# A change to a kernel

A Trainium2 kernel in raw Bass. Each change is traced through the code before it is run; then its result is given, and at the end why.

## The kernel

This version passes the check below. Parts that the changes do not touch are left out, as marked.

~~~python
import concourse.bass as bass
from concourse import mybir
from contextlib import ExitStack
F32, BF16, I32 = mybir.dt.float32, mybir.dt.bfloat16, mybir.dt.int32
ALU = mybir.AluOpType
ACT = mybir.ActivationFunctionType
X = mybir.AxisListType.X
P = 128
def allocators(nc, ctx, stage):
    ctx.enter_context(nc.cleanup_on_exit())
    def sb(name, shape, dtype):
        return ctx.enter_context(nc.sbuf_tensor(f"{stage}_{name}", shape, dtype))
    def ps(name, shape, dtype):
        return ctx.enter_context(nc.psum_tensor(f"{stage}_{name}", shape, dtype))
# ... lines 15 to 22 stand in the diff
        self.TILES = N // P
        self.CHUNKS = 6
        self.W = N // self.CHUNKS
        self.TPC = self.TILES // self.CHUNKS
        self.TURNS = 2 * self.CHUNKS
        HC = self.HC
        self.group_mean, self.identity = group_mean, identity
# ... lines 30 to 48 left out
    def each_image(self, eng, body):
        with eng.Fori(0, self.images // 2 - 1) as pair:
            for i in range(2):
                for c in range(self.CHUNKS):
                    body(pair * 2 + i, i, c, 2)
# ... lines 54 to 56 left out
    def load(self, sp, b, i, image, first=False):
# ... lines 58 to 60 left out
    def transposes(self, pe, b, i, c, first=False):
# ... lines 62 to 64 left out
        for half in range(2):
# ... lines 66 to 68 left out
            for k in range(self.TPC):
                last = nc.tensor.transpose(self.turned[half][0:HC, k * P:(k + 1) * P],
                                           self.x_in[i][:, c * self.TPC + k, half * HC:(half + 1) * HC],
                                           self.identity[:, :])
            last.then_inc(self.tr_full, 1)
    def copies(self, act, b, i, c, read=None, read_count=0):
        if read is not None and c == 0:
            act.wait_ge(read, read_count)
        for half in range(2):
            act.wait_ge(self.tr_full, b * self.TURNS + 2 * c + half + 1)
            self.nc.scalar.copy(self.xn[i][0:self.HC, half, c * self.W:(c + 1) * self.W],
# ... lines 80 to 125 left out
def rope_projections(nc, x, w_qkv, rotation, cos, sin, group_mean, ident, q_parts, k_parts, v_rows, heads, eps):
    images, N, C = x.shape
    HC = C // 2
    D = cos.shape[0]
    d = D // heads
    with ExitStack() as ctx:
        sb, ps, sem = allocators(nc, ctx, "rope")
        identity = sb("identity", [P, P], F32)
# ... lines 134 to 137 left out
        gn = GroupNorm(nc, sb, ps, sem, images, N, C, mean_matrix, identity)
        CH, W, TPC = gn.CHUNKS, gn.W, gn.TPC
# ... lines 140 to 155 left out
        def _(sp):
# ... lines 157 to 161 left out
            def body(b, i, c, following):
# ... lines 163 to 167 left out
                done = parts_out[c % 2]
                sp.dma_start(q_parts[b, 0:3, :, chunk].rearrange("s p n -> p s n"), parts[c % 2][:, 0, :, :]).then_inc(done, 16)
                sp.dma_start(q_parts[b, 3:5, :, chunk].rearrange("s p n -> p s n"), parts[c % 2][:, 0, 0:2, :]).then_inc(done, 16)
                sp.dma_start(k_parts[b, :, :, chunk].rearrange("s p n -> p s n"), parts[c % 2][:, 1, :, :]).then_inc(done, 16)
# ... lines 172 to 189 left out
        def _(pe):
            def body(b, i, c, following):
# ... lines 192 to 203 left out
                for t in range(TPC):
                    at = c * W + t * P
                    nc.tensor.matmul(v_bank[:, t, :], xn[:, 0, at:at + P], w[:, 0, 2, :], start=True, stop=False)
                    done = nc.tensor.matmul(v_bank[:, t, :], xn[0:HC, 1, at:at + P], w[0:HC, 1, 2, :],
                                            start=False, stop=True)
                done.then_inc(v_full, 1)
# ... lines 210 to 216 left out
                for r in range(2):
                    done = nc.tensor.matmul(rot_bank[0:D, r, 0:W], swap[:, :], linear[c % 2][:, r, :], start=True, stop=True)
                done.then_inc(rot_full, 1)
# ... lines 220 to 230 left out
        def _(act):
            def body(b, i, c, following):
                k = b * CH + c
                act.wait_ge(split_done, b * CH + max(c - 1, 0))
                for r in range(2):
                    act.wait_ge(qk_full, k * 2 + r + 1)
                    nc.scalar.copy(linear[c % 2][:, r, :], qk_bank[r][0:D, 0:W]).then_inc(qk_copied, 1)
# ... lines 238 to 254 left out
        def _(dve):
            def body(b, i, c, following):
# ... lines 257 to 265 left out
                nc.vector.tensor_tensor(turned_part[:, :, :], rot_bank[0:D, :, 0:W],
                                        sin_sb[:, chunk].unsqueeze(1).to_broadcast(both), ALU.mult).then_inc(rot_used, 1)
                nc.vector.tensor_tensor(value, value, cos_sb[:, chunk].unsqueeze(1).to_broadcast(both), ALU.mult)
# ... lines 269 to 291 left out
def split_terms(nc, dve, parts, value, rest):
    nc.vector.tensor_copy(parts[0], value)
    dve.drain()
    nc.vector.tensor_tensor(rest, value, parts[0], ALU.subtract)
    dve.drain()
    nc.vector.tensor_copy(parts[1], rest)
    dve.drain()
    return nc.vector.tensor_tensor(parts[2], rest, parts[1], ALU.subtract)
def softmax_heads(nc, q_parts, k_parts, q_runs, k_runs, v_rows, ident, m_rows, out_rows, N, d, scale):
    n_heads = v_rows.shape[0]
    heads = q_parts.shape[2] // d
    K = sum(n for _, n in q_runs) * d
    RUNS = len(q_runs)
    TILES = N // P
    THIRD = N // 3
    QC = THIRD // 2
    VC = THIRD // 4
    STEPS = 3 * TILES
    GROUP = 4
    PIECES = 3
    PT = TILES // PIECES
# ... lines 313 to 321 stand in the diff
        k_piece = [sb(f"k_piece{i}", [K + 3, PT * P], BF16) for i in range(PIECES)]
        v_piece = [sb(f"v_piece{i}", [P, PT, 32], F32) for i in range(PIECES)]
        q_next = [sb(f"q_next{i}", [K, N], BF16) for i in range(2)]
        k_next = [sb(f"k_next{i}", [K, N], BF16) for i in range(2)]
        probs = [sb(f"probs{i}", [P, THIRD], F32) for i in range(4)]
# ... lines 327 to 346 stand in the diff
        block = ctx.enter_context(nc.Block())
        def load_terms(eng, to, parts, runs, h, at, n, loaded):
            row = 0
            for slot, count in runs:
                eng.dma_start(to[row:row + count * d, 0:n],
                              parts[h // heads, slot:slot + count, bass.ds(h % heads * d, d), at:at + n])\
# ... lines 353 to 355 left out
        def _(sp):
            sp.dma_start(identity[:, :], ident).then_inc(ident_in, 16)
            def load_q(h, i):
                load_terms(sp, q_third[i], q_parts, q_runs, h, i * THIRD, THIRD, q_in[i])
            def load_kv(h, i):
                load_terms(sp, k_piece[i], k_parts, k_runs, h, i * PT * P, PT * P, kv_in[i])
                sp.dma_start(v_piece[i][:, :, :], v_rows[h, :, i * PT:(i + 1) * PT, :]).then_inc(kv_in[i], 16)
            def maxes_to_rows(h):
                sp.wait_ge(terms_ready, h + 1)
                sp.dma_start(m_rows[h, :, :].rearrange("t (j c) -> j t c", c=P), max_terms[:, :, :]).then_inc(maxes_out, 16)
            def load_maxes(h, i):
                sp.wait_ge(maxes_out, (h + 1) * 16)
                sp.dma_start(q_third[i][K:K + 3, :], m_rows[h, :, i * THIRD:(i + 1) * THIRD]).then_inc(maxes_in[i], 16)
# ... lines 369 to 374 left out
            with sp.Fori(0, n_heads - 1) as h:
                for i in range(2):
                    sp.wait_ge(scored, h * STEPS + (i + 1) * TILES)
                    load_q(h + 1, i)
                for i in range(PIECES - 1):
                    sp.wait_ge(valued, h * STEPS + 2 * TILES + (i + 1) * PT)
                    load_kv(h + 1, i)
                    if i == 0:
                        maxes_to_rows(h + 1)
                        for third in range(2):
                            load_maxes(h + 1, third)
                sp.wait_ge(scored, (h + 1) * STEPS)
                load_q(h + 1, 2)
                load_maxes(h + 1, 2)
                sp.wait_ge(valued, (h + 1) * STEPS)
                load_kv(h + 1, PIECES - 1)
        @block.gpsimd
        def _(pool):
            def load_next(h, i):
# ... lines 394 to 400 stand in the diff
                    if g == 0:
# ... lines 402 to 416 stand in the diff
                for i in range(2):
                    head(pair * 2 + i, i, 3)
            for following in range(3, -1, -1):
                head(n_heads - 1 - following, 1 - following % 2, following)
# ... lines 421 to 442 stand in the diff
                    pe.wait_ge(maxes_in[third], (h + 1) * 16)
                if third == 0 and t % PT == 0:
# ... lines 445 to 450 stand in the diff
                        last = nc.tensor.matmul(scores[n % 2][32 * g:32 * g + 32, c, 0:QC], k_piece[t // PT][:, at:at + 32],
                                                q_third[third][:, c * QC:(c + 1) * QC], start=True, stop=True)
                last.then_inc(scored, 1)
            def value(h, n):
# ... lines 455 to 463 stand in the diff
            def exponentials(h, i, following):
                done = 0
                def maxima(n):
                    nonlocal done
# ... lines 468 to 486 stand in the diff
                    maxima(2 * n + 1)
                if following:
                    score(h + 1, 0)
                value(h, STEPS - 2)
                value(h, STEPS - 1)
# ... lines 492 to 505 stand in the diff
        def _(dve):
# ... lines 507 to 530 stand in the diff
        def _(act):
# ... lines 532 to 539 stand in the diff
                    if n >= 4:
                        act.wait_ge(valued, h * STEPS + n - 3)
                    else:
# ... lines 543 to 557 stand in the diff
    CH = 6
    W = N // CH
    TPC = W // P
    S = expand.shape[1]
    SW = N // S
    SPC = S // CH
    with ExitStack() as ctx:
        sb, ps, sem = allocators(nc, ctx, "attn_out")
        w = sb("w_out", [D + 1, C], F32)
        copy_rows = sb("copy_rows", [heads * S, S, D], F32)
        rows = [sb(f"rows{i}", [D + 1, N], F32) for i in range(2)]
        totals, inverse = ([sb(f"{n}{i}", [heads * S, SW], F32) for i in range(2)] for n in ("totals", "inverse"))
        residual = [sb(f"residual{i}", [P, TPC, C], F32) for i in range(2)]
        result = [sb(f"result{i}", [P, TPC, C], F32) for i in range(2)]
# ... lines 572 to 581 left out
        def each_image(eng, body):
            with eng.Fori(0, images // 2 - 1) as pair:
                for i in range(2):
                    body(pair * 2 + i, i, True)
# ... lines 586 to 597 left out
        def _(pool):
            for i in range(2):
                nc.gpsimd.memset(rows[i][D:D + 1, :], 1.0).then_inc(ones_row, 1)
                pool.wait_ge(ones_row, i + 1)
            def load_rows(b, i):
                pool.dma_start(totals[i][:, :], head_rows[bass.ds(b * heads, heads), d, :].rearrange("h (s c) -> h s c", s=S)).then_inc(rows_in[i], 16)
                for h in range(heads):
                    pool.dma_start(rows[i][h * d:(h + 1) * d, :], head_rows[b * heads + h, 0:d, :]).then_inc(rows_in[i], 16)
            def image(b, i, following):
                if following:
                    pool.wait_ge(projected, b * CH)
                    pool.nop()
# ... lines 610 to 636 left out
        def _(dve):
# ... lines 638 to 646 left out
            def image(b, i, following):
                for c in range(CH):
                    dve.wait_ge(spread, b * CH + c + 1)
                    part = rows[i][0:D, c * W:(c + 1) * W]
                    nc.vector.tensor_tensor(part, part, spread_bank[c % 2][0:D, 0:W], ALU.mult).then_inc(scaled, 1)
# ... lines 652 to 659 left out
        def _(act):
            with act.Fori(0, images) as b:
                for c in range(CH):
                    act.wait_ge(added, b * CH + c + 1)
                    act.dma_start(tokens(y, b, c), result[c % 2][:, :, :]).then_inc(stored[c % 2], 16)
            for i in range(2):
                act.wait_ge(stored[i], images * (CH // 2) * 16)
def fourier_front(nc, x, w_bias, group_mean, ident, row_dft, y, spectrum, eps):
    images, N, C = x.shape
    HC = C // 2
    TWO, OUT = row_dft.shape
    with ExitStack() as ctx:
        sb, ps, sem = allocators(nc, ctx, "fft_front")
        identity = sb("identity", [P, P], F32)
# ... lines 674 to 676 left out
        gn = GroupNorm(nc, sb, ps, sem, images, N, C, mean_matrix, identity)
        CH, W, TPC = gn.CHUNKS, gn.W, gn.TPC
# ... lines 679 to 682 left out
        result = [sb(f"result{i}", [P, TPC, C], F32) for i in range(2)]
# ... lines 684 to 716 left out
        def _(pe):
            def body(b, i, c, following):
# ... lines 719 to 722 left out
                for n in range(PAIRS):
                    for half in range(2):
                        at = c * W + n * TWO
                        done = nc.tensor.transpose(back_bank[0:TWO, n // 2, (n % 2 * 2 + half) * HC:(n % 2 * 2 + half + 1) * HC],
                                                   xn[0:HC, half, at:at + TWO], identity[0:HC, 0:HC])
                done.then_inc(back_full, 1)
# ... lines 729 to 731 left out
                for t in range(TPC):
                    at = c * W + t * P
                    nc.tensor.matmul(wide_bank[:, t, 0:C], xn[:, 0, at:at + P], w[:, 0, :], start=True, stop=False)
                    done = nc.tensor.matmul(wide_bank[:, t, 0:C], xn[0:HC, 1, at:at + P], w[0:HC, 1, :],
                                            start=False, stop=True)
                done.then_inc(biased, 1)
# ... lines 738 to 803 left out
def fourier_mix(nc, spectrum, column_dft, mix, mix_bias, column_inverse, ident, mixed):
# ... lines 805 to 810 left out
    with ExitStack() as ctx:
        sb, ps, sem = allocators(nc, ctx, "fft_mix")
        identity = sb("identity", [P, P], F32)
# ... lines 814 to 820 left out
        bank = [ps(f"bank{i}", [P, 512], F32) for i in range(4)]
# ... lines 822 to 840 left out
        def _(pe):
            pe.wait_ge(consts_in, 80)
            pe.wait_ge(negated, 1)
            with pe.Fori(0, images) as b:
# ... lines 845 to 881 left out
                for at, width in BACKS:
                    to = take()
                    pe.wait_ge(free, b * USES + 3 * GROUPS + min((at + width - 1) // (2 * C), len(TURNS) - 1) + 1)
# ... lines 885 to 888 left out
        def _(dve):
            dve.wait_ge(consts_in, 80)
            nc.vector.tensor_scalar(weights[:, :, 2, :, :], weights[:, :, 1, :, :], -1.0, None, ALU.mult).then_inc(negated, 1)
# ... lines 892 to 926 left out
def fourier_back(nc, mixed, row_inverse, x, y):
    images, N, C = x.shape
    OUT, TWO = row_inverse.shape
    TILES = N // TWO
    PAIRS = TILES // 2
    PER = 4
    DEEP = 3
    with ExitStack() as ctx:
        sb, ps, sem = allocators(nc, ctx, "fft_back")
        w = sb("row_inverse", [OUT, TWO], F32)
        rows = [sb(f"rows{i}", [OUT, PER, C], F32) for i in range(DEEP)]
        residual = [sb(f"residual{i}", [TWO, PER, C], F32) for i in range(DEEP)]
        result = [sb(f"result{i}", [TWO, PER, C], F32) for i in range(DEEP)]
        bank = [ps(f"bank{i}", [P, 2, 512], F32) for i in range(2)]
# ... lines 941 to 988 left out
    def __init__(self, nc, sb, ps, sem, N, C, identity, turned=None):
        self.nc, self.N, self.C, self.HC = nc, N, C, C // 2
        self.TILES = N // P
        self.CHUNKS = 6
        self.W = N // self.CHUNKS
        self.TPC = self.TILES // self.CHUNKS
        self.identity = identity
# ... lines 996 to 1007 left out
    def load(self, sp, b, image, first=False):
# ... lines 1009 to 1048 left out
def wide_attention(nc, x, w_qk, w_v, w_out, out_bias, ident, y, eps, scale):
    images, N, C = x.shape
    HC = C // 2
    TILES = N // P
    ROWS = N // C
    CHUNKS = [(c, min(512, N - c)) for c in range(0, N, 512)]
    TGROUPS = [(t, min(4, TILES - t)) for t in range(0, TILES, 4)]
    with ExitStack() as ctx:
        sb, ps, sem = allocators(nc, ctx, "wide")
        identity = sb("identity", [P, P], F32)
        wqk, wv = sb("wqk", [HC + 1, 2, 2, 2, P], F32), sb("wv", [HC + 1, 2, C], F32)
        wo, bo = sb("wo", [P, 4, C], F32), sb("bo", [HC, C], F32)
        ring = [ps(f"ring{i}", [P, 512], F32) for i in range(2)]
# ... lines 1062 to 1069 left out
        scores = ps("scores", [P, 5 * 512], F32)
# ... lines 1071 to 1084 left out
        OVER = C - P
# ... lines 1086 to 1119 left out
        def _(pe):
            def projections(b):
                for n in range(USES):
                    pe.wait_ge(proj_free, b * USES + max(n - 3, 0))
                    if n < QK_USES:
                        i, rest = divmod(n, 2 * ln.CHUNKS)
# ... lines 1126 to 1137 left out
            def long_part(i, c):
                at, width = CHUNKS[c]
                nc.tensor.matmul(scores[:, at:at + width], qk_t[:, 0, 0, i * P:(i + 1) * P], qk_t[:, 1, 0, at:at + width],
                                 start=True, stop=False)
            def short_parts(i):
                for c, (at, width) in enumerate(CHUNKS):
                    rows = slice(c % 2 * OVER, c % 2 * OVER + OVER)
# ... lines 1145 to 1147 left out
            def turn(b, i, g):
# ... lines 1149 to 1199 left out
        def _(act):
            with act.Fori(0, images) as b:
                ln.root(act, b)
                ln.copies(act, b, proj_full, b * USES)
                for n in range(USES):
# ... lines 1205 to 1207 left out
                    if n < QK_USES:
                        i, rest = divmod(n, 2 * ln.CHUNKS)
# ... lines 1210 to 1214 left out
                def exponentials(i):
                    act.wait_ge(shifted, b * TILES + i + 1)
                    act.wait_ge(pt_full, (b * TILES + max(i - 1, 0)) * NG)
                    act.wait_ge(scaled, b * TILES + max(i - 1, 0))
                    nc.scalar.activation(probs[i % 2][:, :], scores[:, 0:N], ACT.Exp, bias=shift[:, i % 2:i % 2 + 1],
                                         scale=scale, accum_out=total[:, i % 2:i % 2 + 1]).then_inc(exped, 1)
# ... lines 1221 to 1232 left out
        def _(dve):
# ... lines 1234 to 1251 left out
            def image(b, with_next):
# ... lines 1253 to 1264 left out
                for m in range(TILES // 3):
                    for f in range(2):
                        n = 2 * m + f
                        dve.wait_ge(out_full, b * OUTS + n + 1)
                        rows = residual[:, f, 2 * m:2 * m + 2, :].rearrange("p j c -> p (j c)")
# ... lines 1270 to 1278 left out
        self.nc, self.R, self.T, self.HC, self.identity = nc, rows, tiles, C // 2, identity
# ... lines 1280 to 1304 left out
    def normalise(self, dve, k, i, x, first=False):
# ... lines 1306 to 1315 left out
    def transposes(self, pe, k, i, first=False):
# ... lines 1317 to 1331 left out
def retention_projections(nc, x, rows, slots, top_probs, y, w_qk, w_v, ident, q_parts, k_parts, k_rows, v_rows, heads, eps):
# ... lines 1333 to 1336 left out
    TPC = N // P // CH
    W = TPC * P
    CHUNKS = images * CH
    VH = CH // 2
    with ExitStack() as ctx:
        sb, ps, sem = allocators(nc, ctx, "ret_proj")
        identity = sb("identity", [P, P], F32)
# ... lines 1344 to 1349 left out
        rest = sb("rest", [HC, 2, 2, W], F32)
# ... lines 1351 to 1511 left out
def route_tokens(nc, x, w_route, expert_code, token_row, earlier, ident, rows, slots, top_probs, capacity, eps):
    images, N, C = x.shape
    HC = C // 2
    E = w_route.shape[2]
    T = images * N // P
    CH = 6
    TPC = N // P // CH
    W = TPC * P
    CHUNKS = images * CH
    with ExitStack() as ctx:
        sb, ps, sem = allocators(nc, ctx, "route")
        identity = sb("identity", [P, P], F32)
# ... lines 1524 to 1526 left out
        before_f32, before, ones = sb("before_f32", [P, P], F32), sb("before", [P, P], BF16), sb("ones", [P, P], BF16)
        norm = TokenNorm(nc, sb, ps, sem, P, TPC, C, identity)
# ... lines 1529 to 1533 left out
        top, peak, total, prob, first = (sb(n, [P, T], F32) for n in ("top", "peak", "total", "prob", "first"))
        hot, value, mark = (sb(n, [P, E, T], F32) for n in ("hot", "value", "mark"))
        mark_bf = sb("mark_bf", [P, E, T], BF16)
        sums = [sb(f"sums{i}", [P, E, T], F32) for i in range(2)]
# ... lines 1538 to 1550 left out
        counted, count_summed, ones_set = sem("counted"), sem("count_summed"), sem("ones_set")
# ... lines 1552 to 1567 left out
        def _(sp):
# ... lines 1569 to 1581 left out
            def store(k, i):
                sp.dma_start(chunk_of(rows, k * W + E * capacity), norm.normal[i][:, :, :]).then_inc(own_rows[i], 16)
# ... lines 1584 to 1597 left out
        def _(pool):
            nc.gpsimd.memset(zeros[:, :], 0.0).then_inc(zeros_set, 1)
            pool.wait_ge(zeros_set, 1)
            nc.gpsimd.memset(ones[:, :], 1.0).then_inc(ones_set, 1)
            pool.wait_ge(ones_set, 1)
            norm.set_ones(pool)
            def keep(k, i):
                pool.wait_ge(norm.normed, k + 1)
                pool.nop()
                nc.gpsimd.tensor_copy(tokens[:, bass.ds(k * TPC, TPC), :], norm.normal[i][:, :, :]).then_inc(kept_copy, 1)
# ... lines 1608 to 1618 left out
        def _(pe):
# ... lines 1620 to 1629 left out
            pe.wait_ge(ones_set, 1)
# ... lines 1631 to 1664 left out
        def _(dve):
            def counts(compare, bits):
# ... lines 1667 to 1669 left out
                with nc.allow_low_precision("counts"):
                    nc.vector.reduce_sum(count_bf[:, :], mark[:, :, :], axis=X).then_inc(counted, 1)
            def places(n, marks):
# ... lines 1673 to 1677 left out
                now, width = 0, 1
                while width < T:
# ... lines 1680 to 1682 left out
                    now, width = 1 - now, 2 * width
# ... lines 1684 to 1759 left out
            nc.vector.tensor_tensor(rank[:, :, :], rank[:, :, :], mark[:, :, :], ALU.mult)
# ... lines 1761 to 1764 left out
            nc.vector.tensor_scalar(room[:, :], code[:, :], float(E), float(capacity), ALU.add, ALU.mult)
# ... lines 1766 to 1768 left out
            nc.vector.tensor_tensor(place[:, :, :], place[:, :, :], kept[:, :, :], ALU.mult)
            nc.vector.tensor_reduce(placed[:, :], kept[:, :, :].rearrange("p e t -> p t e"), axis=X, op=ALU.add)
            dve.drain()
            nc.vector.tensor_reduce(slot_f[:, :], place[:, :, :].rearrange("p e t -> p t e"), axis=X, op=ALU.add)
            nc.vector.tensor_scalar(placed[:, :], placed[:, :], -1.0, 1.0, ALU.mult, ALU.add)
            dve.drain()
            nc.vector.tensor_tensor(placed[:, :], placed[:, :], own_row[:, :], ALU.mult)
# ... lines 1776 to 1779 left out
def run_experts(nc, rows, w_in, b_in, w_out, b_out, ident, capacity):
    E, HC, _, F = w_in.shape
    C = 2 * HC
    OVER = C - P
    FT = F // P
    TP = 120
    TILES = capacity // TP
    CHUNKS = 3
    TPC = TILES // CHUNKS
    W = TPC * TP
    with ExitStack() as ctx:
        sb, ps, sem = allocators(nc, ctx, "experts")
        identity = sb("identity", [P, P], F32)
# ... lines 1793 to 1804 left out
        ident_in = sem("ident_in")
        tokens_in, weights_in, stored = ([sem(f"{n}{i}") for i in range(2)] for n in ("tokens_in", "weights_in", "stored"))
        tr_full, tr_copied, hid_full, hid_done, out_full, out_done = (
            sem(n) for n in ("tr_full", "tr_copied", "hid_full", "hid_done", "out_full", "out_done"))
        block = ctx.enter_context(nc.Block())
        NT, NH, NO = 2 * CHUNKS, FT * CHUNKS, 2 * CHUNKS
        WEIGHT_DMAS = 9
# ... lines 1812 to 1818 stand in the diff
                body(E - 2 + i, i, i == 0)
        def chunk_after(e, i, c):
            return (e, i, c + 1) if c + 1 < CHUNKS else (e + 1, 1 - i, 0)
        def bank_of(i, c, f):
            return hid_bank[((i * CHUNKS + c) * FT + f) % 4]
        @block.sync
        def _(sp):
# ... lines 1826 to 1829 left out
                for to, of in [(w1[i][0:HC, :, 0, :], low[:, :, 0, :]), (w1[i][HC:P, :, 0, :], high[0:P - HC, :, 0, :]),
                               (w1[i][0:P - HC, :, 1, :], low[OVER:HC, :, 1, :]), (w1[i][P - HC:P, :, 1, :], high[:, :, 1, :]),
                               (w1_over[i][OVER:P, :, :], high[HC - OVER:HC, :, 0, :]), (w1_over[i][0:OVER, :, :], low[0:OVER, :, 1, :]),
                               (b1[i][:, :], b_in[e, :, :]), (w2[i][:, :, :], w_out[e, :, :, :]),
                               (b2[i][:, :], b_out[e, :].partition_broadcast(TP))]:
                    sp.dma_start(to, of).then_inc(weights_in[i], 16)
            sp.dma_start(identity[:, :], ident).then_inc(ident_in, 16)
# ... lines 1837 to 1843 stand in the diff
                    load_tokens(e + 2, i)
                    sp.wait_ge(out_done, (e + 1) * NO)
# ... lines 1846 to 1852 stand in the diff
                    pool.dma_start(expert_rows(pair * 2 + i), results[i][:, :, :]).then_inc(stored[i], 16)
            for i in range(2):
                pool.wait_ge(stored[i], E // 2 * 16)
        @block.tensor
        def _(pe):
            def turn(e, i, g, first=False):
# ... lines 1859 to 1863 left out
                for t in range(TPC):
                    last = nc.tensor.transpose(tr_bank[part][:, t * TP:(t + 1) * TP],
                                               tokens[i][:, c * TPC + t, part * OVER:part * OVER + P], identity[0:TP, 0:TP])
# ... lines 1867 to 1893 left out
            def body(e, i, following):
                for c in range(CHUNKS):
# ... lines 1896 to 1899 left out
                    if following:
                        turn(e + 1, 1 - i, 2 * c)
# ... lines 1902 to 1904 left out
                    if following:
                        turn(e + 1, 1 - i, 2 * c + 1)
# ... lines 1907 to 1953 left out
def retention_heads(nc, q_parts, k_parts, q_runs, k_runs, v_rows, decay, out_rows, N, d):
    n_heads = v_rows.shape[0]
    heads = q_parts.shape[2] // d
    K = sum(n for _, n in q_runs) * d
    RUNS = len(q_runs)
    TILES = N // P
    HALF = N // 2
    QC = HALF // 3
    VC = HALF // 4
    STEPS = 2 * TILES
    PIECES = 3
    PT = TILES // PIECES
    with ExitStack() as ctx:
        sb, ps, sem = allocators(nc, ctx, "retention")
        table = sb("decay_table", [P, 2 * N - P], F32)
        q_half = [sb(f"q_half{i}", [K, HALF], BF16) for i in range(2)]
        k_piece = [sb(f"k_piece{i}", [K, PT * P], BF16) for i in range(PIECES)]
        v_piece = [sb(f"v_piece{i}", [P, PT, 32], F32) for i in range(PIECES)]
        weights = [sb(f"decayed{i}", [P, HALF], F32) for i in range(4)]
        third = [sb(f"third{i}", [P, QC], F32) for i in range(3)]
        scores = [ps(f"scores{i}", [P, 3, 512], F32) for i in range(2)]
        sums = [ps(f"sums{i}", [P, 512], F32) for i in range(2)]
        result = [sb(f"result{i}", [P, VC], F32) for i in range(2)]
        table_in = sem("table_in")
        q_in = [sem(f"q_in{i}") for i in range(2)]
        kv_in = [sem(f"kv_in{i}") for i in range(PIECES)]
        scored, decayed, valued = sem("scored"), sem("decayed"), sem("valued")
        third_copied, third_decayed = sem("third_copied"), sem("third_decayed")
        copied, stored = sem("copied"), [sem(f"stored{i}") for i in range(2)]
# ... lines 1983 to 1994 left out
        def _(sp):
# ... lines 1996 to 1998 left out
            def load_kv(h, i):
                load_terms(sp, k_piece[i], k_parts, k_runs, h, i * PT * P, PT * P, kv_in[i])
                sp.dma_start(v_piece[i][:, :, :], v_rows[h, :, i * PT:(i + 1) * PT, :]).then_inc(kv_in[i], 16)
            def store(h, half):
                sp.wait_ge(copied, h * 2 + half + 1)
                for g in range(4):
                    at = half * HALF + g * VC
                    sp.dma_start(out_rows[h, :, at:at + VC], result[half][32 * g:32 * g + d, :]).then_inc(stored[half], 16)
# ... lines 2007 to 2010 left out
            with sp.Fori(0, n_heads - 1) as h:
                sp.wait_ge(scored, h * STEPS + TILES)
                load_q(h + 1, 0)
                store(h, 0)
                for i in range(PIECES):
                    sp.wait_ge(valued, h * STEPS + TILES + (i + 1) * PT)
# ... lines 2017 to 2021 left out
            for half in range(2):
                sp.wait_ge(stored[half], n_heads * 64)
        @block.tensor
        def _(pe):
            def score(h, n, first):
                half, t = divmod(n, TILES)
                if n % TILES == 0:
                    pe.wait_ge(q_in[half], (h + 1) * 16 * RUNS)
                if half == 0 and t % PT == 0:
                    pe.wait_ge(kv_in[t // PT], (h + 1) * 16 * (RUNS + 1))
                if not first or n >= 2:
                    pe.wait_ge(decayed, h * STEPS + n - 1)
                    pe.wait_ge(third_copied, h * STEPS + n - 1)
                for c in range(3):
                    for g in range(4):
                        at = t % PT * P + 32 * g
                        last = nc.tensor.matmul(scores[n % 2][32 * g:32 * g + 32, c, 0:QC], k_piece[t // PT][:, at:at + 32],
                                                q_half[half][:, c * QC:(c + 1) * QC], start=True, stop=True)
                last.then_inc(scored, 1)
            def value(h, n, first=False):
                half, t = divmod(n, TILES)
                pe.wait_ge(decayed, h * STEPS + n + 1)
                pe.wait_ge(third_decayed, h * STEPS + n + 1)
                if t == 0 and not first:
                    pe.wait_ge(copied, h * 2 + half - 1)
# ... lines 2047 to 2064 left out
        def _(dve):
            def head(h, first=False):
                for n in range(STEPS):
                    dve.wait_ge(scored, h * STEPS + n + 1)
                    if not first or n >= 4:
                        dve.wait_ge(valued, h * STEPS + n - 3)
                    nc.vector.tensor_tensor(weights[n % 4][:, 0:2 * QC].rearrange("p (c q) -> p c q", c=2),
                                            scores[n % 2][:, 0:2, 0:QC],
                                            table[:, table_at(n):table_at(n) + 2 * QC].rearrange("p (c q) -> p c q", c=2),
                                            ALU.mult).then_inc(decayed, 1)
# ... lines 2075 to 2079 left out
        def _(pool):
            def head(h, first=False):
                for n in range(STEPS):
                    pool.wait_ge(third_copied, h * STEPS + n + 1)
                    if not first or n >= 4:
                        pool.wait_ge(valued, h * STEPS + n - 3)
# ... lines 2086 to 2093 left out
        def _(act):
            def copy_sums(h, half):
                act.wait_ge(valued, h * STEPS + (half + 1) * TILES)
                act.wait_ge(stored[half], h * 64)
                nc.scalar.copy(result[half][:, :], sums[half][:, 0:VC]).then_inc(copied, 1)
            def head(h, first=False):
                for n in range(STEPS):
                    act.wait_ge(scored, h * STEPS + n + 1)
                    if not first or n >= 3:
                        act.wait_ge(third_decayed, h * STEPS + n - 2)
                    nc.scalar.copy(third[n % 3][:, :], scores[n % 2][:, 2, 0:QC]).then_inc(third_copied, 1)
# ... lines 2105 to 2112 left out
def retention_output(nc, x, head_rows, k_rows, group_mean, w_t, ident, y, heads, eps):
# ... lines 2114 to 2121 left out
    TPC = HH // 2
# ... lines 2123 to 2125 left out
    with ExitStack() as ctx:
        sb, ps, sem = allocators(nc, ctx, "ret_out")
        identity = sb("identity", [P, P], F32)
        mean_matrix = sb("mean_matrix", [HC, HC], F32)
        raw, signs = sb("raw", [HC, 2, C], F32), sb("signs", [HC, 2, C], F32)
        rows = [sb(f"rows{i}", [HC, N], F32) for i in range(2)]
# ... lines 2132 to 2137 left out
        norm = TokenNorm(nc, sb, ps, sem, U, TPC, C, identity)
        bank = [ps(f"bank{i}", [P, 512], F32) for i in range(2)]
# ... lines 2140 to 2163 left out
        def _(sp):
            def load_rows(b, rh):
                image_rows = head_rows[bass.ds(b * heads, heads), :, :].rearrange("h r n -> (h r) n")
                sp.dma_start(rows[rh][:, :], image_rows[rh * HC:(rh + 1) * HC, :]).then_inc(rows_in[rh], 16)
# ... lines 2168 to 2195 left out
        def _(pool):
            def add_keys(b, rh):
                pool.wait_ge(rows_in[rh], (b + 1) * 32)
                nc.gpsimd.tensor_tensor(rows[rh][:, :], rows[rh][:, :], keys[rh][:, :], ALU.add).then_inc(keyed, 1)
# ... lines 2200 to 2206 left out
        def _(pe):
            def group(rhs, count):
# ... lines 2209 to 2344 left out
def dit_blocks(nc, x, first, fourier, wide, experts, retention, sign_w, tables, out):
# ... lines 2346 to 2351 left out
    D = heads * d
# ... lines 2353 to 2368 left out
    E = experts["w_in"].shape[0]
    T = images * N // P
    capacity = int(1.25 * images * N / E)
    rows = scratch("expert_rows", (E * capacity + images * N, C))
# ... lines 2373 to 2419 left out
def kernel(**inputs):
# ... lines 2421 to 2427 left out
    E = given["L2_ffn_w1"].shape[0]
# ... lines 2429 to 2450 left out
    first = {"w_qkv": np.stack([by_halves(g("Wq").T, g("q_bias")), by_halves(g("Wk").T), by_halves(g("Wv").T, g("v_bias"))], 2),
             "cos": np.tile(g("rope_cos").T, (8, 1)), "sin": np.tile(g("rope_sin").T, (8, 1)),
             "w_out": np.concatenate([g("Wp").T, g("bp")[None]])}
# ... lines 2454 to 2489 left out
    result = run_bass_kernel_spmd(nc, [arrays], core_ids=[0])
    return result.results[0]["out"].reshape(B, H, W, C)
~~~

## The check

Each version is built for the chip and then run in the instruction-level simulator with its race detector on. The run must end, and the outputs must be finite and agree with the reference within bounds. A version can fail by a data race, a semaphore race, a deadlock, NaN or inf, wrong values, a read of memory that it has not written, or a refusal by the build. The simulator fills memory that was never written with NaN and refuses most reads of bytes that still belong to an earlier tile.

## Change 1, to the kernel above

~~~diff
--- before.py
+++ after.py
@@ -15,8 +15,6 @@
     def sem(name):
         return nc.alloc_semaphore(f"{stage}_{name}")
     return sb, ps, sem
-def hinted(nc, eng, start, end):
-    return nc.Fori(start, end, engines=bass.OrderedEngineSet([eng.engine]), hint_back_edge=True)
 class GroupNorm:
     def __init__(self, nc, sb, ps, sem, images, N, C, group_mean, identity):
         self.nc, self.images, self.N, self.HC = nc, images, N, C // 2
@@ -313,9 +311,11 @@
     CHUNKS = [(c, min(512, N - c)) for c in range(0, N, 512)]
     NC = len(CHUNKS)
     MAXES = TILES * NC
-    AHEAD = 23
-    TURN = STEPS - 14
-    RING = MAXES + 1
+    AHEAD = MAXES // 3
+    TURN = STEPS - STEPS // 3
+    TOP_STEP = TURN + 3
+    DEEP = 3
+    LONG = 10
     with ExitStack() as ctx:
         sb, ps, sem = allocators(nc, ctx, "softmax")
         q_third = [sb(f"q_third{i}", [K + 3, THIRD], BF16) for i in range(3)]
@@ -327,20 +327,22 @@
         identity = sb("identity", [P, P], F32)
         part_max = sb("part_max", [P, TILES, NC], F32)
         row_max = sb("row_max", [P, TILES], F32)
-        neg_max = sb("neg_max", [TILES, P], F32)
+        tops = sb("tops", [TILES, P], F32)
         rest = sb("rest", [TILES, P], F32)
         max_terms = sb("max_terms", [TILES, 3, P], BF16)
         result = [sb(f"result{i}", [P, VC], F32) for i in range(2)]
         scores = [ps(f"scores{i}", [P, 2, 512], F32) for i in range(2)]
-        sums = [ps(f"sums{i}", [P, 512], F32) for i in range(2)]
-        ring = [ps(f"ring{i}", [P, 512], F32) for i in range(2)]
+        sums = ps("sums", [P, 512], F32)
+        ring = [ps(f"ring{i}", [P, 512], F32) for i in range(DEEP)]
+        turned_top = scores[TOP_STEP % 2][0:TILES, 1, QC:QC + P]
         ident_in = sem("ident_in")
         q_in = [sem(f"q_in{i}") for i in range(3)]
         kv_in = [sem(f"kv_in{i}") for i in range(PIECES)]
         next_in = [sem(f"next_in{i}") for i in range(2)]
         scored, exped, valued = sem("scored"), sem("exped"), sem("valued")
         ring_full, ring_free = sem("ring_full"), sem("ring_free")
-        row_ready, terms_ready = sem("row_ready"), sem("terms_ready")
+        row_ready, top_turned, top_copied = sem("row_ready"), sem("top_turned"), sem("top_copied")
+        term_made, terms_ready = sem("term_made"), sem("terms_ready")
         maxes_out = sem("maxes_out")
         maxes_in = [sem(f"maxes_in{i}") for i in range(3)]
         copied, stored, ones_set = sem("copied"), sem("stored"), sem("ones_set")
@@ -394,7 +396,7 @@
                 load_terms(pool, q_next[i], q_parts, q_runs, h, 0, N, next_in[i])
                 load_terms(pool, k_next[i], k_parts, k_runs, h, 0, N, next_in[i])
             for i in range(PIECES):
-                pool.memset(k_piece[i][K:K + 3, :], 1.0).then_inc(ones_set, 1)
+                pool.memset(k_piece[i][K:K + 3, :], -1.0).then_inc(ones_set, 1)
             def store_sums(h, third):
                 for g in range(4):
                     at = third * THIRD + g * VC
@@ -402,15 +404,31 @@
                         pool.wait_ge(copied, h * 3 + third + 1)
                     pool.dma_start(out_rows[h, :, at:at + VC], result[third % 2][32 * g:32 * g + d + 1, :])\
                         .then_inc(stored, 16)
+            def top_terms(h):
+                pool.wait_ge(top_copied, h + 1)
+                pool.wait_ge(maxes_out, h * 16)
+                pool.nop()
+                nc.gpsimd.tensor_copy(max_terms[:, 0, :], tops[:, :]).then_inc(term_made, 1)
+                pool.wait_ge(term_made, h * 3 + 1)
+                nc.gpsimd.tensor_tensor(rest[:, :], tops[:, :], max_terms[:, 0, :], ALU.subtract).then_inc(term_made, 1)
+                pool.wait_ge(term_made, h * 3 + 2)
+                pool.nop()
+                nc.gpsimd.tensor_copy(max_terms[:, 1, :], rest[:, :]).then_inc(term_made, 1)
+                pool.wait_ge(term_made, h * 3 + 3)
+                nc.gpsimd.tensor_tensor(max_terms[:, 2, :], rest[:, :], max_terms[:, 1, :], ALU.subtract)\
+                  .then_inc(terms_ready, 1)
             def head(h, i, following):
                 store_sums(h, 0)
                 store_sums(h, 1)
+                if following:
+                    top_terms(h + 1)
                 if following > 2:
-                    pool.wait_ge(ring_full, (h + 1) * RING + MAXES)
+                    pool.wait_ge(ring_full, (h + 2) * MAXES)
                     load_next(h + 3, 1 - i)
                 store_sums(h, 2)
             for i in range(2):
                 load_next(i, i)
+            top_terms(0)
             pool.wait_ge(ring_full, MAXES)
             load_next(2, 0)
             with pool.Fori(0, n_heads // 2 - 2) as pair:
@@ -421,22 +439,22 @@
             pool.wait_ge(stored, n_heads * 192)
         @block.tensor
         def _(pe):
-            def max_chunk(h, i, m):
+            def max_chunk(h, i, m, first=False):
                 j, c = divmod(m, NC)
                 at, width = CHUNKS[c]
                 if m == 0:
                     pe.wait_ge(next_in[i], (h - i + 2) * 16 * RUNS)
-                pe.wait_ge(ring_free, h * RING + max(m - 1, 0))
+                if not first or m >= DEEP:
+                    pe.wait_ge(ring_free, h * MAXES + m - DEEP + 1)
                 for g in range(4):
                     rows = j * P + 32 * g
-                    last = nc.tensor.matmul(ring[m % 2][32 * g:32 * g + 32, 0:width], q_next[i][:, rows:rows + 32],
+                    last = nc.tensor.matmul(ring[m % DEEP][32 * g:32 * g + 32, 0:width], q_next[i][:, rows:rows + 32],
                                             k_next[i][:, at:at + width], start=True, stop=True)
                 last.then_inc(ring_full, 1)
-            def max_transpose(h):
-                pe.wait_ge(ring_free, h * RING + MAXES - 1)
+            def turn_top(h):
                 pe.wait_ge(row_ready, h + 1)
-                nc.tensor.transpose(ring[MAXES % 2][0:TILES, 0:P], row_max[:, :], identity[:, :]).then_inc(ring_full, 1)
-            def score(h, n, first=False):
+                nc.tensor.transpose(turned_top, row_max[:, :], identity[:, :]).then_inc(top_turned, 1)
+            def score(h, n, first=False, last_head=False):
                 third, t = divmod(n, TILES)
                 if t == 0:
                     pe.wait_ge(q_in[third], (h + 1) * 16 * RUNS)
@@ -445,6 +463,8 @@
                     pe.wait_ge(kv_in[t // PT], (h + 1) * 16 * (RUNS + 1))
                 if n or not first:
                     pe.wait_ge(exped, h * STEPS + n - 1)
+                if n == TOP_STEP + 2 and not last_head:
+                    pe.wait_ge(top_copied, h + 2)
                 for c in range(2):
                     for g in range(4):
                         at = t % PT * P + 32 * g
@@ -455,9 +475,9 @@
                 third, t = divmod(n, TILES)
                 pe.wait_ge(exped, h * STEPS + n + 1)
                 if t == 0:
-                    pe.wait_ge(copied, h * 3 + max(third - 1, 0))
+                    pe.wait_ge(copied, h * 3 + third)
                 for g in range(4):
-                    last = nc.tensor.matmul(sums[third % 2][32 * g:32 * g + 32, 0:VC], v_piece[t // PT][:, t % PT, :],
+                    last = nc.tensor.matmul(sums[32 * g:32 * g + 32, 0:VC], v_piece[t // PT][:, t % PT, :],
                                             probs[n % 4][:, g * VC:(g + 1) * VC],
                                             start=(t == 0), stop=(t == TILES - 1))
                 last.then_inc(valued, 1)
@@ -468,19 +488,17 @@
                     turn, steps = 2 * TURN, 2 * STEPS
                     share = AHEAD + (MAXES - AHEAD) * (n + 1) // turn if n < turn else MAXES + AHEAD * (n + 1 - turn) // (steps - turn)
                     while following and done < min(share, MAXES if following == 1 else MAXES + AHEAD):
-                        if done == MAXES:
-                            max_transpose(h + 1)
                         if done < MAXES:
                             max_chunk(h + 1, 1 - i, done)
                         else:
                             max_chunk(h + 2, i, done - MAXES)
                         done += 1
-                    if following == 1 and done == MAXES and n == turn:
-                        max_transpose(h + 1)
                 done = AHEAD
                 for n in range(STEPS):
                     if n:
-                        score(h, n)
+                        score(h, n, last_head=not following)
+                    if n == TOP_STEP and following:
+                        turn_top(h + 1)
                     maxima(2 * n)
                     if n >= 2:
                         value(h, n - 2)
@@ -492,14 +510,14 @@
             pe.wait_ge(ident_in, 16)
             pe.wait_ge(ones_set, PIECES)
             for m in range(MAXES):
-                max_chunk(0, 0, m)
-            max_transpose(0)
+                max_chunk(0, 0, m, first=True)
+            turn_top(0)
             for m in range(AHEAD):
                 max_chunk(1, 1, m)
             score(0, 0, first=True)
-            with pe.Fori(0, n_heads // 2 - 1) as pair:
-                for i in range(2):
-                    exponentials(pair * 2 + i, i, 2)
+            with pe.Fori(0, (n_heads - 2) // LONG) as run:
+                for i in range(LONG):
+                    exponentials(run * LONG + i, i % 2, 2)
             exponentials(n_heads - 2, 0, 1)
             exponentials(n_heads - 1, 1, 0)
         @block.vector
@@ -507,24 +525,13 @@
             def maxima(h):
                 for m in range(MAXES):
                     j, c = divmod(m, NC)
-                    dve.wait_ge(ring_full, h * RING + m + 1)
-                    nc.vector.reduce_max(part_max[:, j, c:c + 1], ring[m % 2][:, 0:CHUNKS[c][1]], axis=X)\
+                    dve.wait_ge(ring_full, h * MAXES + m + 1)
+                    nc.vector.reduce_max(part_max[:, j, c:c + 1], ring[m % DEEP][:, 0:CHUNKS[c][1]], axis=X)\
                       .then_inc(ring_free, 1)
-                dve.wait_ge(ring_free, h * RING + MAXES)
+                dve.wait_ge(ring_free, (h + 1) * MAXES)
+                dve.wait_ge(top_turned, h)
                 nc.vector.reduce_max(row_max[:, :], part_max[:, :, :], axis=X).then_inc(row_ready, 1)
-                dve.wait_ge(ring_full, h * RING + RING)
-                dve.wait_ge(maxes_out, h * 16)
-                nc.vector.tensor_scalar(neg_max[:, :], ring[MAXES % 2][0:TILES, 0:P], -1.0, None, ALU.mult)\
-                  .then_inc(ring_free, 1)
-                dve.drain()
-                nc.vector.tensor_copy(max_terms[:, 0, :], neg_max[:, :])
-                dve.drain()
-                nc.vector.tensor_tensor(rest[:, :], neg_max[:, :], max_terms[:, 0, :], ALU.subtract)
-                dve.drain()
-                nc.vector.tensor_copy(max_terms[:, 1, :], rest[:, :])
-                dve.drain()
-                nc.vector.tensor_tensor(max_terms[:, 2, :], rest[:, :], max_terms[:, 1, :], ALU.subtract)\
-                  .then_inc(terms_ready, 1)
+                dve.wait_ge(row_ready, h + 1)
             with dve.Fori(0, n_heads) as h:
                 maxima(h)
         @block.scalar
@@ -532,8 +539,12 @@
             def copy_sums(h, third):
                 act.wait_ge(valued, h * STEPS + (third + 1) * TILES)
                 act.wait_ge(stored, h * 192 + (128 if third == 2 else 0))
-                nc.scalar.copy(result[third % 2][:, :], sums[third % 2][:, 0:VC]).then_inc(copied, 1)
-            def exponentials(h, first, last):
+                nc.scalar.copy(result[third % 2][:, :], sums[:, 0:VC]).then_inc(copied, 1)
+            def copy_top(h):
+                act.wait_ge(top_turned, h + 1)
+                act.wait_ge(terms_ready, h)
+                nc.scalar.copy(tops[:, :], turned_top).then_inc(top_copied, 1)
+            def exponentials(h, first, last, last_head=False):
                 for n in range(STEPS):
                     third, t = divmod(n, TILES)
                     act.wait_ge(scored, h * STEPS + n + 1)
@@ -543,15 +554,20 @@
                         act.wait_ge(valued, h * STEPS)
                     nc.scalar.activation(probs[n % 4][:, :].rearrange("p (c q) -> p c q", c=2),
                                          scores[n % 2][:, :, 0:QC], ACT.Exp, scale=scale).then_inc(exped, 1)
+                    if n == TOP_STEP and not last_head:
+                        copy_top(h + 1)
                     if t == 1 and third:
                         copy_sums(h, third - 1)
                     elif t == 1 and not first:
                         copy_sums(h - 1, 2)
                 if last:
                     copy_sums(h, 2)
-            with act.Fori(0, n_heads // GROUP) as group:
+            copy_top(0)
+            with act.Fori(0, n_heads // GROUP - 1) as group:
                 for i in range(GROUP):
                     exponentials(group * GROUP + i, i == 0, i == GROUP - 1)
+            for i in range(GROUP):
+                exponentials(n_heads - GROUP + i, i == 0, i == GROUP - 1, i == GROUP - 1)
 def attention_output(nc, x, head_rows, w_out, expand, y, heads, d):
     images, N, C = x.shape
     D = heads * d
@@ -1812,7 +1828,7 @@
         def expert_rows(e):
             return rows[bass.ds(e * capacity, capacity), :].rearrange("(t p) c -> p t c", p=TP)
         def each_expert(eng, body):
-            with hinted(nc, eng, 0, E // 2 - 1) as pair:
+            with eng.Fori(0, E // 2 - 1) as pair:
                 for i in range(2):
                     body(pair * 2 + i, i, True)
             for i in range(2):
@@ -1837,7 +1853,7 @@
             for i in range(2):
                 load_tokens(i, i)
                 load_weights(i, i)
-            with hinted(nc, sp, 0, E // 2 - 1) as pair:
+            with sp.Fori(0, E // 2 - 1) as pair:
                 for i in range(2):
                     e = pair * 2 + i
                     sp.wait_ge(tr_full, (e + 1) * NT)
@@ -1846,7 +1862,7 @@
                     load_weights(e + 2, i)
         @block.gpsimd
         def _(pool):
-            with hinted(nc, pool, 0, E // 2) as pair:
+            with pool.Fori(0, E // 2) as pair:
                 for i in range(2):
                     pool.wait_ge(out_done, (pair * 2 + i + 1) * NO)
                     pool.nop()
~~~

### Trace

1. Hunks in order.
- `hinted` is removed; the three expert loops become plain `Fori` with the same bounds.
- Constants: `AHEAD = MAXES // 3`, `TURN`, `TOP_STEP`, `DEEP = 3`, `LONG = 10`; `RING` is gone.
- `tops` replaces `neg_max`; one `sums` bank; three `ring` banks; `turned_top` is a view inside `scores[TOP_STEP % 2]`; new semaphores `top_turned`, `top_copied`, `term_made`.
- Pool: the extra `k_piece` rows become -1.0; `top_terms` moves here; the `ring_full` count changes.
- PE: `max_chunk`, `turn_top`, a `top_copied` wait in `score`, a tighter `copied` wait in `value`, a loop of `LONG` heads.
- DVE: the split is removed; waits on `top_turned` and `row_ready`.
- ACT: `copy_top`; the last group is peeled.

2. Sizes. N is not printed. The old `TURN = STEPS - 14`, `scores` of `5 * 512` read as `0:N`, and `CH = 6` with `W // P` fit N = 2304 (N a multiple of 768, at most 2560). Then TILES = 18, THIRD = 768, QC = 384, VC = 192, STEPS = 54, NC = 5, MAXES = 90, AHEAD = 30, TURN = 36, TOP_STEP = 39. For N = 1536: STEPS = 36, TURN = 24, TOP_STEP = 27. TOP_STEP is odd in both.

3. PSUM space. `scores` 2 × 2 banks, `sums` 1, `ring` 3: 8 banks, as before (4 + 2 + 2). `turned_top` is `scores[1][0:18, 1, 384:512]`: fp32, inside the second bank of `scores[1]`, in columns the score matmuls (`0:QC`) do not write. It lies in partitions 0 to 17, quadrant 0, which the score matmul with g = 0, c = 1 also writes and the Exp also reads.

4. Head loop. `n_heads = v_rows.shape[0]` is not printed. ACT needs a multiple of GROUP = 4 and PE needs `(n_heads - 2) % 10 == 0`. The tiling `np.tile(..., (8, 1))` suggests 8 heads; with 4 images, 32 heads give 3 runs of 10 plus 2. The image count is left out, so this stays open and nothing rests on it.

5. Ring counts. Chunk m of head h waits `ring_free >= h * 90 + m - 2`. Global index G = 90h + m uses bank m % 3 = G % 3, since 90 % 3 = 0. The previous user is G − 3, whose reduce makes the count G − 2. Exact. For h = 0, m < 3 the wait is skipped by `first=True`. Pool's `ring_full >= (h + 2) * MAXES` means head h + 1 has finished reading `q_next[1 - i]`, the buffer `load_next(h + 3, 1 - i)` refills.

6. `row_max`. DVE writes it for head h after `top_turned >= h`, so the transpose of head h − 1 has read it. PE reads it after `row_ready >= h + 1`. The closing `dve.wait_ge(row_ready, h + 1)` keeps the next head's `part_max` writes behind the final reduce. In the schedule, `share` reaches MAXES at n = 71, step 35, before `turn_top` at step 39, so `row_ready` can arrive.

7. `sums` in one bank. `value` with t = 0 waits `copied >= h * 3 + third`: all earlier thirds are copied out. Can it deadlock? `value(h, 18)` is issued at PE step 20. `copy_sums(h, 0)` follows Exp 19 and needs `valued >= 18`, from `value(h, 17)` at step 19; Exp 19 needs `score(h, 19)`, also issued. For third 0, `copy_sums(h - 1, 2)` follows Exp 1 of head h, and `value(h, 0)` comes at step 2, after `score(h, 1)`. No cycle. The copy waits `valued >= (third + 1) * TILES`, and the next writer waits for the copy.

8. Pool terms. `top_terms(h)` waits `top_copied >= h + 1` and `maxes_out >= h * 16`, the DMA that read the previous `max_terms`. Each dependent Pool instruction waits on `term_made` at 3h + 1, 3h + 2, 3h + 3; three increments per head match. All operands are SBUF. ACT rewrites `tops` only after `terms_ready >= h`. The sign moves from `neg_max` to the -1.0 rows, so the product is still −max.

9. `turned_top` in steady state, head h, step 39. PE issues `score(h, 39)` into `scores[1]`, its last matmul increments `scored`, then `turn_top(h + 1)` waits `row_ready >= h + 2` and writes `scores[1][0:18, 1, 384:512]`. ACT at n = 39 waits `scored >= 54h + 40` and `valued >= 54h + 36`, then reads `scores[1][:, :, 0:QC]`, both banks, all quadrants. Does a line order this Exp against the transpose? `valued >= 54h + 36` comes from `value(h, 35)`, issued at step 37, before the transpose. The wait on `top_turned` stands in `copy_top`, after the Exp. On the PE side `turn_top` waits only on `row_ready`, which DVE raises without any wait that covers this Exp. Both instructions are released by the end of `score(h, 39)`. So a PE write and an ACT read of bank 1 of `scores[1]`, quadrant 0, are unordered, at disjoint columns. The Trainium skill, PSUM — Partial Sum Buffer, states that two engines on one bank × quadrant collide even at different addresses, and that the guard goes by bank × quadrant, not by address. This occurs on every head that has a follower, first at h = 0.

10. The rest of that step. `copy_top(h + 1)` reads after `top_turned >= h + 2`. `score(h, 40)` writes `scores[0]`. `score(h, 41)` waits `top_copied >= h + 2` before writing `scores[1]`, which closes that pair.

11. Prologue. `turn_top(0)` writes `turned_top`; ACT's `copy_top(0)` reads it. The next write to `scores[1]` is `score(0, 1)`, waiting `exped >= 0 * 54 + 1 - 1 = 0`, which is no wait, and the `top_copied` wait applies only at n = 41. Is there an indirect order? `score(0, 0)` waits `maxes_in[0] >= 16`. That needs `load_maxes`, which waits `maxes_out`, from `maxes_to_rows`, which waits `terms_ready >= 1`, from `top_terms(0)`, which waits `top_copied >= 1`. SP's prologue calls are left out, but these functions are the only printed incrementers. The chain places the copy before `score(0, 0)` starts.

12. Counts at the end. `top_turned` and `top_copied` each reach n_heads: one in the prologue, one per head with a follower. ACT's `last_head` is true only for head n_heads − 1, as is PE's `not following`. Pool runs `top_terms(h + 1)` for `following` 3, 2, 1. The expert loops keep their bounds and waits.

13. Weighing. Counts in steps 5 to 8 and 10 to 12 close. Step 9 leaves an unordered PE transpose and ACT Exp in one PSUM bank and quadrant, reached at step 39 of head 0 on every schedule. The bytes are disjoint, so the version would pass only if the detector went by address alone; the check lists bank conflicts among races. A head count that does not fit `LONG` would hang only much later. The forecast is a bank conflict reported as a data race.

Verdict before the run: it fails with a data race (chance of passing: 24 in 100).

### Result

The version failed with a data race.

~~~text
PsumBankConflict: PSUM bank conflict (core 0): Activation READ(softmax_scores1) and the earlier PE WRITE(softmax_scores1) both use PSUM bank 3, partitions 0-31, and nothing orders them: the earlier instruction is PE instruction #1650 and engine Activation is only synchronized with PE instructions through #1649.
Prior Instruction I-4037 :  PE Matmult wait:S[softmax_row_ready]>=R[PE_tmp_3953] out=[dt.float32@softmax_scores1_set+896:[[1024, 18], [1, 128]]] in=[dt.float32@softmax_identity_set:[[128, 128], [1, 128]], dt.float32@softmax_row_max_set:[[18, 128], [1, 18]]] start_tensor_calc=True stop_tensor_calc=True is_transpose=True tile_size=(128, 32) tile_position=(0, 0)  update:S[softmax_top_turned]++1
Current Instruction I-20660 : ACT Activation wait:S[softmax_valued]>=R[Activation_tmp_20633] out=[dt.float32@softmax_probs3_set:[[768, 128], [1, 768]]] in=[dt.float32@softmax_scores1_set:[[1024, 128], [512, 2], [1, 384]], 0, 0.28867513459481287, 0] func=ActivationFunctionType.Exp  update:S[softmax_exped]++1
~~~

## Trying a fix

Step 9 found this fault: the transpose is PE #1650 (I-4037), unordered with the Exp I-20660 in bank 3, partitions 0-31; `+896` is 512 + 384. The repair puts Exp `TOP_STEP` before `turn_top`; waiting after `score(h, TOP_STEP + 1)` lets PE issue that score first.

~~~diff
--- before.py
+++ after.py
@@ -498,5 +498,6 @@
                     if n:
                         score(h, n, last_head=not following)
-                    if n == TOP_STEP and following:
+                    if n == TOP_STEP + 1 and following:
+                        pe.wait_ge(exped, h * STEPS + n)
                         turn_top(h + 1)
                     maxima(2 * n)
~~~

At step 40 the wait for `h * STEPS + 40` counts Exp 39, so its read ends before the transpose. Exp 39 needs only `score(h, 39)` and `value(h, 35)`, both issued already, so no cycle arises. `copy_top` still finishes before `score(h, 41)`. The remaining risks are a head count that does not fit `LONG` and a hidden fault in the prologue or the Pool terms; both look smaller than the chance of a clean run. Chance of passing: 86 in 100.

The patched version passed the check.

The run confirms that the wait for Exp `TOP_STEP` before `turn_top` removes the conflict and lets the run end; on a chip the patched version was not run. The patch cures the fault. It gives up the transpose at step 39 and holds PE's later step-40 work, the `maxima` chunks included, until Exp 39 ends. The prologue's `turn_top(0)` needs no mending by the chain in step 11, which rests on left-out SP lines.

## Why change 1 failed

The deciding rule comes from the Trainium skill, PSUM — Partial Sum Buffer: accesses of two engines to one bank × quadrant must be ordered, even at disjoint columns. Before the change the transpose wrote a `ring` bank, which the Exp never reads, ordered by `ring_free` and `ring_full`. On a chip, by that page, an overlap gives `PSUM_COLLISION`, status 1004, and likely wrong reads (not run).

The trace in hindsight. Step 9 decided it; its counts 54h + 40 and 54h + 36 recount correctly.

Step 7 is false for some heads: "`copy_sums(h - 1, 2)` follows Exp 1 of head h". For h a nonzero multiple of `GROUP` = 4, `not first` skips it and `if last` issues it after Exp 53 of head h − 1. The step's finding of no cycle stands.

Step 2 guessed N = 2304; the message confirms 18 tiles, 768 and 384. Step 4 left the head count open; the patched version keeps `LONG` and passed, so it fits. Step 11 rested on left-out SP prologue lines; the patched version leaves the prologue as it was and passed, which agrees with that chain.

Step 13's doubt about checking by address alone is settled: the detector checks bank and quadrant. Its claim that "the check lists bank conflicts among races" is false as written: the printed check names data races and does not mention bank conflicts; only the result shows that one is counted as a data race.

To carry over. When a PE output is moved into spare columns of a PSUM bank that another engine reads or writes, check that waits, direct or through a chain, order it against every access by another engine to that bank × quadrant, not only against the reader of the new columns.
